# A change to a kernel

A Trainium2 kernel in raw Bass. Each change is traced through the code before it is run; then its result is given, and at the end why.

## The inputs

The reference program's inputs, by name, type and shape:

~~~text
x: float32 [128, 64, 128]
adj: int32 [128, 64, 64]
L0_gnn_W: float32 [128, 128]
L0_gnn_a: float32 [256, 1]
L0_ffn_Wg: float32 [8, 128]
L0_ffn_bg: float32 [8]
L0_ffn_W1: float32 [8, 512, 128]
L0_ffn_b1: float32 [8, 512]
L0_ffn_W2: float32 [8, 128, 512]
L0_ffn_b2: float32 [8, 128]
L1_gnn_weight: float32 [3, 128, 128]
L1_gnn_w_ih: float32 [384, 128]
L1_gnn_w_hh: float32 [384, 128]
L1_gnn_b_ih: float32 [384]
L1_gnn_b_hh: float32 [384]
L1_ffn_gate_w: float32 [128, 16]
L1_ffn_gate_b: float32 [16]
L1_ffn_w1: float32 [16, 128, 256]
L1_ffn_w2: float32 [16, 128, 256]
L1_ffn_w3: float32 [16, 256, 128]
~~~

## The kernel

This version passes the check below. Parts that the changes do not touch are left out, as marked.

~~~python
import concourse.bass as bass
from concourse import mybir
from contextlib import ExitStack
F32 = mybir.dt.float32
BF16 = mybir.dt.bfloat16
I32 = mybir.dt.int32
U32 = mybir.dt.uint32
ALU = mybir.AluOpType
ACT = mybir.ActivationFunctionType
AX = mybir.AxisListType
P = 128
GRAPHS, N, D = 128, 64, 128
TOKENS = GRAPHS * N
NT = TOKENS // P
G = 4
NG = NT // G
GN = G * P
PAIR = 2
UNROLL = 8
TURN = 4
PACK, BITS = 4, 4
LEAD = 2
SPREAD = 4
KNOWN = 80
HELD = 4
FLIGHTS = 2 * UNROLL
DOUBLE = 2 * P
# ... lines 28 to 35 stand in the diff
E0, H0 = 8, 512
E1, H1 = 16, 256
TOPK = 2
LAYERS = 3
REGION = TOKENS + P
ROW = D + 1
class Steps:
    def __init__(self, sem, names):
        self.sem, self.names = sem, names.split()
    def upto(self, name, s):
        return s * len(self.names) + (self.names.index(name) + 1)
def wait(eng, steps, name, s):
    if type(s) is int and s < 0:
        return
    eng.wait_ge(steps.sem, steps.upto(name, s))
def alone(eng, c):
    eng.nop(nofuse=True)
def behind(at, n):
    return type(at.s) is not int or at.s >= n
class At:
    def __init__(self, i, j):
        self.i, self.j = i, j
        self.s = 2 * i + j if type(i) is int else (i * 2 + j if j >= 0 else i * 2 - (-j))
        self.b = j % 2
        k = j // 2
        self.half = i + k if type(i) is int or k >= 0 else i - (-k)
    def back(self, n):
        return self.s - n
def prev(at):
    return At(at.i, at.j - 1)
def tiles_of(experts):
    most = (TOKENS * TOPK - experts) // P + experts
    return -(-most // 8) * 8
def words_of(experts):
    return tiles_of(experts) // PACK
def program(nc, x, adj, gat_w, gat_wT, gat_a2, gate0_w, gate0_b, w1, b1, w2, b2,
            gnn_wT, w_ihT, w_hhT, b_ih, b_hh, gate1_w, gate1_b, w12, w3, out):
    with ExitStack() as ctx:
        def sb(name, shape, dt=F32):
            return ctx.enter_context(nc.sbuf_tensor(name, shape, dt))
        c = Shared()
        c.semaphore = lambda name: ctx.enter_context(nc.semaphore(name))
        c.queue0 = nc.dram_tensor("queue0", (E0 * (REGION + P), ROW), F32, kind="Internal").ap()
        c.queue1 = nc.dram_tensor("queue1", (E1 * (REGION + P), ROW), F32, kind="Internal").ap()
        c.result0 = nc.dram_tensor("result0", (TOPK * TOKENS + 2 * E0 * P, D), F32, kind="Internal").ap()
        c.result1 = nc.dram_tensor("result1", (TOPK * TOKENS + 2 * E1 * P, D), F32, kind="Internal").ap()
        c.x = sb("x_res", [P, NT, D])
        c.ident = sb("ident", [P, P])
        c.before = sb("before", [P, P], BF16)
        c.ones = sb("ones", [P, P], BF16)
        c.iota_e = sb("iota_e", [P, E1 + 1])
        c.region = sb("region", [P, E1 + 1])
        c.carry = sb("carry", [P, E1])
        c.ids = sb("ids", [P, TOPK, NT], I32)
        c.prob = sb("prob", [P, TOPK, NT])
        c.half_neg = sb("half_neg", [P, G])
        c.pad = sb("pad", [P, 2 * E1, ROW])
        c.iota_j = sb("iota_j", [P, PACK])
        c.digit = sb("digit", [P, PACK])
        c.tile_row = sb("tile_row", [1, tiles_of(E1)], I32)
        c.tile_words = sb("tile_words", [1, LEAD + words_of(E1) + PACK], I32)
        c.carry_i = sb("carry_i", [1, E1], I32)
        c.gnn_w = sb("gnn_w", [D, LAYERS * D])
        c.w_ih = sb("w_ih_sb", [D, 3 * D])
        c.w_hh = sb("w_hh_sb", [D, 3 * D])
        c.w_agg = sb("w_agg", [D, LAYERS, 3 * D])
        c.b_ih = sb("b_ih_sb", [D, 3])
        c.b_hh = sb("b_hh_sb", [D, 3])
        c.gate1_w = sb("gate1_w_sb", [D, E1])
        c.gate1_b = sb("gate1_b_sb", [P, E1])
        c.filled = ctx.enter_context(nc.semaphore("filled"))
        c.half_made = ctx.enter_context(nc.semaphore("half_made"))
        c.pad_made = ctx.enter_context(nc.semaphore("pad_made"))
        c.constants_made = ctx.enter_context(nc.semaphore("constants_made"))
        c.landed = [[ctx.enter_context(nc.semaphore(f"landed{b}_{q}")) for q in range(SPREAD)] for b in range(TURN)]
        c.landed_before = [[0] * SPREAD for b in range(TURN)]
        c.sent = [ctx.enter_context(nc.semaphore(f"sent{k}")) for k in range(UNROLL)]
        c.sent_before = [0] * UNROLL
        c.sent_first = [ctx.enter_context(nc.semaphore(f"sent_first{k}")) for k in range(UNROLL)]
        c.iota_single = sb("iota_single", [P, SINGLES])
# ... lines 116 to 321 left out
    for one, before in zip(c.landed[q], c.landed_before[q]):
# ... lines 323 to 473 left out
class TokenTables:
# ... lines 475 to 535 left out
    def doubles_3(self, v, c, batch):
        n = self.n
        passed, weighed, row = self.passed[:, 0:FOUR, :], self.weighed[:, 0:FOUR, 0:n - 1], self.row[:, 0:FOUR]
        at = slice(batch * FOUR, (batch + 1) * FOUR)
# ... lines 540 to 547 left out
        with self.exact():
            v.tensor_reduce(self.words[:, batch:batch + 1], self.expert[:, 0:FOUR], AX.X, ALU.add)
# ... lines 550 to 614 left out
def gat_and_experts(nc, c, x, adj, gat_w, gat_wT, gat_a2, gate_w, gate_b, weights, small_weights, up_b, down_b):
    with ExitStack() as ctx:
# ... lines 617 to 630 left out
        turns = -(-(pairs + 2 + FIRST_SLOT) // FOUR)
# ... lines 632 to 675 left out
        def scores_at(s):
            return ps_y[:, 0:G * E0] if s + 2 < EARLY else ps_o[:, 0, 0:G * E0]
        def ranks_at(s):
            return ps_y[:, G * E0:G * E0 + (G + 1) * E0] if s + 2 < EARLY else ps_o[:, 1, 0:(G + 1) * E0]
# ... lines 680 to 691 left out
        before = [[0] * UNROLL, c.sent_before[:]]
# ... lines 693 to 713 left out
        def stages(T, j):
            p = FOUR * T + j - FIRST_SLOT
# ... lines 716 to 718 left out
        def _(sp):
# ... lines 720 to 741 left out
            for p in range(pairs):
                slot = Slot(p)
                if slot.double and p % FOUR == 0:
                    batch = p // FOUR
                    sp.wait_ge(tables.made, batch + 1)
                    for s in range(0 if batch == 0 else batch + 2, batch + 3):
# ... lines 748 to 804 left out
        def _(v):
# ... lines 806 to 888 left out
                carry, ranks_ps = c.carry[:, 0:E0], ranks_at(s)
                wait(v, QK, "ranked", s)
                wait(v, VK, "carried", s - 1)
                v.tensor_tensor(rank[:], ranks_ps[:, 0:G * E0].rearrange("p (t e) -> p t e", t=G),
                                carry[:, None, :].to_broadcast([P, G, E0]), ALU.add).then_inc(VK.sem, 1)
                wait(v, VK, "ranked", s)
                v.tensor_tensor(carry, ranks_ps[:, G * E0:(G + 1) * E0], carry, ALU.add).then_inc(VK.sem, 1)
                v.tensor_tensor(pick[:], hot[:], rank[:, None, :, :].to_broadcast([P, TOPK, G, E0]),
                                ALU.mult).then_inc(VK.sem, 1)
                wait(v, VK, "pick", s)
                with nc.allow_low_precision(reason="one term of each sum is not zero, a whole number"):
                    v.tensor_reduce(slots[s % TURN][:], pick[:], AX.X, ALU.add).then_inc(VK.sem, 1)
            def begin(slot):
                v.wait_ge(x_turned, slot.p + 1)
                if slot.p >= UNROLL:
                    for t in range(PAIR):
                        v.wait_ge(sent[t][slot.k], before[t][slot.k] + 16 * (slot.p // UNROLL))
                v.tensor_copy(ids[slot.k][:], xq[slot.p % HELD][:, :, D:ROW]).then_inc(ids_copied, 1)
                if slot.p >= 2:
                    v.wait_ge(h_made, 2 * (slot.p - 1))
                for t in range(1 if slot.double else PAIR):
                    last = v.tensor_copy(up_of[slot.b][:, t * wide:(t + 1) * wide],
                                         up[:, bass.ds(expert_of(slot, t) * wide, wide)])
                last.then_inc(up_copied, 1)
            def relu(slot):
                v.wait_ge(h_made, 2 * slot.p + 2)
                if slot.p >= 2:
                    v.wait_ge(y_made, slot.p - 1)
                if slot.double:
                    for q in range(2):
                        last = v.tensor_scalar(hT[slot.b][:, (2 + q) * DOUBLE:(3 + q) * DOUBLE],
                                               ps_up[1][:, q * DOUBLE:(q + 1) * DOUBLE],
                                               up_b[:, bass.ds(expert_of(slot, 0) * chunks + 2 + q, 1)], 0.0, ALU.add,
                                               ALU.max)
                    last.then_inc(hT_vec, 1)
                else:
                    for q in range(chunks):
                        last = v.tensor_scalar(hT[slot.b][:, wide + q * P:wide + (q + 1) * P], ps_up[1][:, q * P:(q + 1) * P],
                                               up_b[:, bass.ds(expert_of(slot, 1) * chunks + q, 1)], 0.0, ALU.add, ALU.max)
                    last.then_inc(hT_vec, 1)
            def add_bias(slot):
                v.wait_ge(y_made, slot.p + 1)
                pairs_y = ps_y.rearrange("p (t d) -> p t d", t=PAIR)
                if slot.double:
                    v.tensor_tensor(y[slot.k][:], pairs_y, down_b[:, bass.ds(expert_of(slot, 0) * D, D)][:, None, :]
                                    .to_broadcast([P, PAIR, D]), ALU.add).then_inc(y_copied, 1)
                else:
                    for t in range(PAIR):
                        last = v.tensor_tensor(y[slot.k][:, t, :], pairs_y[:, t, :],
                                               down_b[:, bass.ds(expert_of(slot, t) * D, D)], ALU.add)
                    last.then_inc(y_copied, 1)
            def rest(at_up, at_down):
                if at_up:
                    relu(at_up)
                if at_down:
                    add_bias(at_down)
            stats_1(0)
            aggregate(norm1, VN1, 0)
            copy_products()
            mask(0)
            shift(norm1, VN1, AN1, 0)
            for T in range(turns):
                g, before_g, two_back, next_g = group(T), group(T - 1), group(T - 2), group(T + 1)
                batch = T - 4
                if T < EARLY:
                    stats_1(next_g)
                    aggregate(norm1, VN1, next_g)
                    if before_g is not None:
                        update(before_g)
                    shift(norm1, VN1, AN1, next_g)
                    if before_g is not None:
                        wait(v, VU, "x1", before_g)
                        stats(norm2, VN2, before_g)
                        aggregate(norm2, VN2, before_g)
                    mask(next_g)
                    attend(g)
                    if before_g is not None:
                        shift(norm2, VN2, AN2, before_g)
                    if two_back is not None:
                        route(two_back)
                    mixed(g)
                    if two_back is not None:
                        place(two_back)
                    if batch == 0:
                        wait(v, VK, "carried", batch + 2)
                        tables.doubles_1(v, c)
                        tables.doubles_2(v, c)
                        tables.doubles_3(v, c, batch)
                    continue
                now, at_up, at_down = stages(T, 0)
                if two_back is not None:
                    route(two_back)
                if now:
                    begin(now)
                rest(at_up, at_down)
                if before_g is not None:
                    update(before_g)
                if T == NG + 2:
                    tables.singles_1(v, c)
                now, at_up, at_down = stages(T, 1)
                if g is not None:
                    attend(g)
                if now:
                    begin(now)
                if two_back is not None:
                    place(two_back)
                rest(at_up, at_down)
                if before_g is not None:
                    stats(norm2, VN2, before_g)
                    aggregate(norm2, VN2, before_g)
                if 0 <= batch < tables.batches:
                    wait(v, VK, "carried", batch + 2)
                    tables.doubles_1(v, c)
                if T == NG + 2:
                    tables.singles_2(v, c)
                now, at_up, at_down = stages(T, 2)
                if before_g is not None:
                    shift(norm2, VN2, AN2, before_g)
                if now:
                    begin(now)
                if next_g is not None:
                    stats_1(next_g)
                    aggregate(norm1, VN1, next_g)
                rest(at_up, at_down)
                if next_g is not None:
                    mask(next_g)
                if T == NG + 2:
                    tables.singles_3(v, c)
                if 0 <= batch < tables.batches:
                    tables.doubles_2(v, c)
                now, at_up, at_down = stages(T, 3)
                if next_g is not None:
                    shift(norm1, VN1, AN1, next_g)
                if g is not None:
                    mixed(g)
                if now:
                    begin(now)
                if 0 <= batch < tables.batches:
                    tables.doubles_3(v, c, batch)
                rest(at_up, at_down)
                if T == NG + 2:
                    tables.real_tiles(v, c)
                    v.wait_ge(c.prob_step, 1)
                    v.tensor_scalar(c.den[:], c.gap[:], 1.0, None, ALU.add)
                    v.drain()
                    v.reciprocal(c.prob[:, 0, :], c.den[:])
                    v.drain()
                    v.tensor_tensor(c.prob[:, 1, :], c.gap[:], c.prob[:, 0, :], ALU.mult)
        @block.scalar
        def _(act):
            expert_of = TileExperts(nc, act, tables)
            act.wait_ge(c.half_made, 1)
            act.preload_act_table_set("natural_log_exp_and_others")
            act.activation(act_warm[:], c.half_neg[:, 0:1], ACT.Exp)
            act.wait_ge(fixed, 1)
            def inverse_std(m, V, A, s):
                wait(act, V, "agg", s)
                act.activation(m.log[:], m.mv[:, :, 1], ACT.Ln, bias=eps[:]).then_inc(A.sem, 1)
                wait(act, A, "log", s)
                act.activation(m.rstd[:], m.log[:], ACT.Exp, scale=-0.5).then_inc(A.sem, 1)
            def normalise_to(dst, m, s):
                for t in range(G):
                    last = act.activation(dst[:, t, 0:D], c.x[:, s * G + t, :], ACT.Identity,
                                          bias=m.shift[:, t:t + 1], scale=m.rstd[:, t:t + 1])
                return last
            def normalise_1(s):
                wait(act, VN1, "shift", s)
# ... lines 1056 to 1108 left out
            for T in range(turns):
                g, before_g, next_g = group(T), group(T - 1), group(T + 1)
                if T < EARLY:
# ... lines 1112 to 1177 left out
        def _(pe):
# ... lines 1179 to 1188 left out
            def score_rows(s):
                pe.wait_ge(turned_out, turn_of["r", s] + 1)
                if s + 2 < EARLY:
# ... lines 1192 to 1199 left out
            def project(s):
# ... lines 1201 to 1213 left out
                if s >= EARLY:
# ... lines 1215 to 1229 left out
            def mix(s):
                pe.wait_ge(turned_out, turn_of["p", s] + 1)
                wait(pe, AH, "h", s)
                if s >= EARLY:
# ... lines 1234 to 1277 left out
            for T in range(turns):
                g, before_g, two_back = group(T), group(T - 1), group(T - 2)
                if T < EARLY:
# ... lines 1281 to 1387 left out
        def after(eng, s, u, back=0):
# ... lines 1389 to 1770 left out
        before = [[c.landed_before[k // SPREAD][k % SPREAD] for k in range(UNROLL)], c.sent_before[:]]
# ... lines 1772 to 2082 left out
~~~

## The check

Each version is built for the chip and then run in the instruction-level simulator with its race detector on. The run must end, and the outputs must be finite and agree with the reference within bounds. A version can fail by a data race, a semaphore race, a deadlock, NaN or inf, wrong values, a read of memory that it has not written, or a refusal by the build. The simulator fills memory that was never written with NaN and refuses most reads of bytes that still belong to an earlier tile. The race detector takes semaphore waits and drains, with what follows from them, as order. Queue order serves between TensorE's matmuls and transposes, except in the row-tile case below; on another engine it does not order a compute instruction's write after an earlier compute instruction's read, whatever the distance. It also counts as data races, when nothing orders them, two engines on one PSUM bank and 32-partition quadrant, reads included; two matmuls from different row tiles of one tiling mode into one bank and quadrant; and two Pool instructions in which different Q7 cores both read or both write the same 16 partitions, the cores being counted from each operand's start partition. A wait on an engine's compute instruction covers its earlier compute instructions. Most reads of SBUF or PSUM bytes last written under another tensor's name are refused, padding included.

## Change 1, to the kernel above

~~~diff
--- before.py
+++ after.py
@@ -28,8 +28,8 @@
 FOUR = 4
 DOUBLES = 56
 SINGLES = 24
-FIRST_SLOT = 21
-EARLY = 5
+FIRST_SLOT = 24
+EARLY = 6
 OUT_BUFFERS = 8
 NEG = -float(1 << 55)
 EPS = 1e-5
~~~

### Trace

1. The diff has one hunk with two constants. `FIRST_SLOT` goes from 21 to 24 and touches `stages` (p = 4T + j − FIRST_SLOT) and `turns`. `EARLY` goes from 5 to 6 and touches the vector, scalar and PE turn loops, the ps_y or ps_o choice in `scores_at` and `ranks_at`, and the `s + 2 < EARLY` and `s >= EARLY` tests on PE. No buffer changes shape, and no semaphore is added or removed.

2. Turn arithmetic. NT = 8192/128 = 64 and NG = 16. `tiles_of(8)` gives 127 + 8 = 135, rounded to 136, which equals 2·56 + 24. So pairs is most likely 56 + 12 = 68; its definition is left out. Then turns = ceil((68+2+21)/4) = 23 before and ceil(94/4) = 24 after. The last slot has two further stage positions: p = 67 falls at T = 22, j = 3, and p = 69 at T = 23, j = 1. The tail fits.

3. Do slots still start outside the early turns? Before, p = 0 was at T = 5, j = 1, with EARLY 5. After, p = 0 is at 4·6 + 0 − 24, so T = 6, j = 0, with EARLY 6. Turns 0 to 5 only give negative p, and the early branch runs no `begin`. No slot is dropped.

4. PSUM choice. `s + 2 < EARLY` now puts s = 3 in ps_y as well, and that group is routed and placed on VectorE at T = 5. The scores take columns 0..31 of ps_y and the ranks columns 32..71. The first `add_bias` that needs ps_y belongs to p = 0, at T = 6 or later. VectorE passes T = 5's `place` before then, though the PE wait that must cover it is in lines left out. Nothing printed shows a conflict here.

5. Token tables on VectorE, where `batch = T - 4`. The early branch has only `if batch == 0:` around `doubles_1`, `doubles_2` and `doubles_3(v, c, batch)`, followed by `continue`. The later branch has `if 0 <= batch < tables.batches`.
   Before: T = 4 is early with batch 0, and T = 5 is a late turn with batch 1.
   After: T = 4 is early with batch 0. T = 5 is early with batch 1, the test fails and `continue` leaves the turn. T = 6 is late with batch 2.
   Does anything else make batch 1? The singles and `real_tiles` calls are all at T = NG + 2 = 18, far later. No printed call passes batch 1.

6. Which bytes does that leave out? `doubles_3` writes `self.words[:, batch:batch + 1]` by `tensor_reduce`, and forms `at = slice(batch * FOUR, (batch + 1) * FOUR)`, which is 4..8 for batch 1. So words column 1 and entries 4..7 are skipped. Batch 2 writes column 2 and `at` 8..12, since its index comes from T and not from a running count. An initial fill of `words` would be in lines left out and is not shown.

7. Does the wait stop the consumer before it reads the hole? SP does `sp.wait_ge(tables.made, batch + 1)` at p % 4 == 0. Taking one increment per batch (the increment line is left out), made is 1 after T = 4, 2 after T = 6 and 3 after T = 7. At p = 0 the need is 1, which is met. At p = 4 the batch is 1 and the need is 2, which T = 6's batch 2 meets. The count passes on the wrong batch, so SP goes on to slots 4..7 with the table entries of batch 1 never produced.
   VectorE also uses `expert_of(slot, t)` in `begin` for p = 4 at T = 7, as an index into `up` through `bass.ds`. An unwritten word there yields a meaningless expert number as well.

8. What follows if execution continued? For 56 doubles batches run 0..13, so 13 calls are made instead of 14. At p = 52 the need is made ≥ 14. The last double batch, 13, is made at T = 17 and brings the count to 13. Under the one-increment reading SP would then wait for ever, unless a singles step also increments. This hang comes 48 slots after the first read of the hole.

9. Singles timing. They are made at T = 18; the first single, p = 56, now falls at T = 20, j = 0, against T = 19, j = 1 before. That has more slack and no problem.

10. Weighing. The certain fault on every schedule is that batch 1 of the token tables is skipped at T = 5. The first consequence should be at p = 4: a read of table words or rows never written, or an index out of range taken from them. The later shortage on `tables.made` is a hang at p = 52, and it would be met first only if the tables were filled beforehand in unseen lines. The forecast is a failure by reading unwritten memory, with deadlock second.

Verdict before the run: it reads memory that it has not written, or goes out of bounds (chance of passing: 2 in 100).

### Result

The version read memory that it had not written, or went out of bounds.

~~~text
RuntimeError: Attempt to read data for sbuf tensor tt_rows (id: 93) accessed memory that's uninitialized
~~~

## Trying a fix

Steps 5 to 7 found this fault. The `tt_rows` (id 93) of the message is likely the table whose entries 4..7 batch 1 should fill. The repair must make batch 1 at T = 5, after `place(3)`, so the early guard has to admit every batch from 0.

~~~diff
--- before.py
+++ after.py
@@ -970,5 +970,5 @@
                     if two_back is not None:
                         place(two_back)
-                    if batch == 0:
+                    if 0 <= batch < tables.batches:
                         wait(v, VK, "carried", batch + 2)
                         tables.doubles_1(v, c)
~~~

Batches 0 and 1 are now made at T = 4 and 5, and the later turns continue with 2, so entries and the count on `tables.made` agree again. The wait on "carried" for s = 3 follows `place(3)` in the same turn. The risk left is in lines not printed: the use of ps_y for s = 3, or a left-out schedule tied to the old `EARLY`, may hide a second fault. Chance of passing: 77 in 100.

The patched version passed the check.

The run confirms that making batch 1 in the early branch removes the refusal and that the sums and order then pass; the patched version was not run on a chip. The patch cures the fault, keeps both new constants and adds no order beyond what every batch already has. The forecast's doubt about ps_y for s = 3 did not come true in this check. That `tt_rows` is the table of entries 4..7 is inferred from its name and rests on left-out lines.

## Why change 1 failed

The rule that decides the case comes from the code: each batch has to be made in exactly one turn, whichever branch that turn takes. Before the change, `if batch == 0:` was enough because the early branch ended at T = 4. The refusal comes from the check. A chip would be harmed too: by the code, slots 4 to 7 would take rows and experts from entries never computed (not run).

The trace in hindsight. The forecast was right. Step 5 decided it by running T = 4 and 5 under both values of `EARLY`, and T = 6 under the new one; step 7 showed why the wait lets the reader through. The recount agrees: p = 4 falls at T = 7, j = 0; the batches are 0..13, so 13 calls remain of 14; p = 52 asks for 14.

The doubt in step 6 is about an initial fill of `words`, and the result does not settle it: the message shows only that bytes of `tt_rows` were never written. The one increment per batch in steps 7 and 8, `pairs` in step 2 and the PE wait in step 4 rest on left-out lines. The shortage at p = 52 was not reached in the failing run. It is absent from the patched version, which makes all 14 batches.

To carry over. When a constant that divides a loop into an early branch and a late branch moves, list the work index of each turn near the border and check that each index is built exactly once. A wait on a count of batches does not show which batch was made.
